# A change to a kernel

A Trainium2 kernel in raw Bass. Each change is traced through the code before it is run; then its result is given, and at the end why.

## The inputs

From the reference program:

~~~python
kernel_name = 'mk_vit_tower_d2_tok_img256_r4_e4b103'
~~~

The reference program's inputs, by name, type and shape:

~~~text
x: float32 [4, 3, 224, 224]
L0_tok_ln1_g: float32 [192]
L0_tok_ln1_b: float32 [192]
L0_tok_W1: float32 [192, 64]
L0_tok_b1: float32 [64]
L0_tok_ln2_g: float32 [64]
L0_tok_ln2_b: float32 [64]
L0_tok_Wp1: float32 [64, 64]
L0_tok_bp1: float32 [64]
L0_tok_lnp_g: float32 [64]
L0_tok_lnp_b: float32 [64]
L0_tok_Wp2: float32 [64, 64]
L0_tok_bp2: float32 [64]
L0_attn_wq: float32 [64, 64]
L0_attn_wk: float32 [64, 64]
L0_attn_wv: float32 [64, 64]
L0_attn_wa: float32 [64, 128]
L0_attn_wg: float32 [64, 64]
L0_attn_wo: float32 [64, 64]
L0_attn_gn_weight: float32 [64]
L0_attn_gn_bias: float32 [64]
L0_attn_bias: float32 [64]
L0_ffn_sW1: float32 [64, 64]
L0_ffn_sb1: float32 [64]
L0_ffn_sW2: float32 [64, 128]
L0_ffn_sb2: float32 [128]
L0_ffn_sW3: float32 [128, 64]
L0_ffn_sb3: float32 [64]
L0_ffn_eW1: float32 [4, 64, 128]
L0_ffn_eb1: float32 [4, 128]
L0_ffn_eW2: float32 [4, 128, 64]
L0_ffn_eb2: float32 [4, 64]
L0_ffn_eW3: float32 [4, 64, 64]
L0_ffn_eb3: float32 [4, 64]
L0_ffn_gW: float32 [64, 4]
L0_ffn_gb: float32 [4]
L1_attn_Q: float32 [8, 32, 64]
L1_attn_K: float32 [8, 32, 64]
L1_attn_VO: float32 [8, 64, 64]
L1_ffn_router_w: float32 [8, 64]
L1_ffn_w1: float32 [8, 64, 64]
L1_ffn_b1: float32 [8, 64]
L1_ffn_w2: float32 [8, 64, 64]
L1_ffn_b2: float32 [8, 64]
~~~

## The kernel

This version passes the check below. Parts that the changes do not touch are left out, as marked.

~~~python
from contextlib import ExitStack
import numpy as np
import concourse.bass as bass
from concourse import mybir
from concourse.alu_op_type import AluOpType as ALU
F32 = mybir.dt.float32
F32R = mybir.dt.float32r
ACT = mybir.ActivationFunctionType
AX = mybir.AxisListType
B, C, IMG, PS = 4, 3, 224, 8
NP = IMG // PS
TOK = NP * NP
HALF = TOK // 2
HCOL = NP // 2
D = 64
FEAT = C * PS * PS
KF = FEAT // 2
REP = 3
# ... lines 19 to 21 left out
REST = HALF % T
OROWS = D + REST
HEADS, R = 8, 32
# ... lines 25 to 35 left out
OJ, OC = 2, HCOL // 2
GROUPS = 7
class Tally:
    def __init__(self, start=0):
        self.n, self.reg = start, 0
    def one(self):
        self.n += 1
        return 1
# ... lines 44 to 48 left out
    before = {t: t.n for t in per}
# ... lines 50 to 57 left out
TABLE_A = [("ident", 128), ("w1_t", FEAT), ("c64", D), ("ln1_g", 2), ("ln1_b", 2), ("b1", 1),
           ("wp1_t", 128), ("wp2_t", 128), ("wo_t", 128), ("wp2", 128),
           ("wg", 128), ("wo", 128), ("sw1", 128), ("ew1", E0 * 128), ("ew2", E0 * D),
           ("ew3", E0 // 2 * D), ("sw2", 2 * 128), ("sw3", D), ("gw", R), ("eb3", 128),
           ("sel0", E0 * 128), ("gb", 2 * E0), ("idx0", E0),
           ("qk", 2 * 2 * 2 * 128), ("vo", HEADS * D), ("fold", D), ("e63", 1),
           ("ln2_g", 1), ("ln2_b", 1), ("bp1", 1),
           ("lnp_g", 1), ("lnp_b", 1), ("bp2", 1), ("gn_w", 1), ("gn_b", 1), ("abias", 1),
           ("sb1", 1), ("eb1", E0), ("sb2", 1), ("eb2", E0 // 2), ("sb3", 1)]
TABLE_B = [("ident", 128), ("center", 128), ("mean", 128), ("router", R), ("mw1", PAIRS * 128),
           ("mw2", PAIRS * D), ("mb2", 128), ("sel1", E1 * 128), ("idx1", E1), ("mb1", PAIRS)]
def columns(table):
    at, out = 0, {}
    for name, n in table:
        out[name] = (at, at + n)
        at += n
    return out, at
COLS_A, WIDTH_A = columns(TABLE_A)
EARLY_A = COLS_A["wp1_t"][0]
COLS_B, WIDTH_B = columns(TABLE_B)
def build(nc, x, table_a, table_b, out):
    ctx = ExitStack()
    with ctx:
        def sem(name):
            return ctx.enter_context(nc.semaphore(name))
        def sb(stack, name, shape, dt=F32):
            return stack.enter_context(nc.sbuf_tensor(name, shape, dt))
        wb = sb(ctx, "wb", [128, WIDTH_B])
        H = sb(ctx, "H", [128, B, HALF])
        xhat = sb(ctx, "xhat", [128, B, HALF])
        eps = sb(ctx, "eps", [128, 1])
        means = sb(ctx, "means", [128, R])
        spread = sb(ctx, "spread", [128, 128])
        VB = sb(ctx, "VB", [128, HEADS, 2 * D + 2])
# ... lines 92 to 94 left out
        mhl = sb(ctx, "mhl", [T, 2 * NT], F32R)
        mT = sb(ctx, "mT", [2 * NT, T], F32R)
        reg1 = ExitStack()
        state = sb(reg1, "state", [128, B, HALF])
        act = sb(reg1, "act", [128, B, HALF])
        sel0r = sb(reg1, "sel0r", [96, E0 // 2, 2, 128], F32R)
        eb3r = sb(reg1, "eb3r", [96, 2, 128], F32R)
# ... lines 102 to 107 stand in the diff
        biasc = sb(reg1, "biasc", [128, 3])
        ycol = sb(reg1, "ycol", [128, 1])
        patches = ExitStack()
        X = sb(patches, "X", [T, C, PS, IMG])
        xn = sb(patches, "xn", [T, 2, 4, FEAT])
        xT = sb(patches, "xT", [KF, 2, 2, 4 * T])
# ... lines 114 to 118 left out
        h1 = sb(reg1, "h1", [128, E0, 2, HALF])
        h2 = sb(reg1, "h2", [128, E0 // 2, 2, HALF])
        s1 = sb(reg1, "s1", [128, HALF])
        s2 = sb(reg1, "s2", [128, 2, HALF])
        gate0 = Gate(lambda n, shape, dt=F32: sb(reg1, n, shape, dt), E0)
        wT0 = sb(reg1, "wT0", [96, HALF], F32R)
        reg1.close()
        reg1 = ExitStack()
        QKH = sb(reg1, "QKH", [128, 2, B * 2, TOK], F32R)
        QKL = sb(reg1, "QKL", [128, 2, B * 2, TOK], F32R)
# ... lines 129 to 146 left out
        reg1.close()
        reg1 = ExitStack()
        sqm = sb(reg1, "sqm", [128, B, HALF])
        rsm = sb(reg1, "rsm", [128, HALF])
        wT1 = sb(reg1, "wT1", [96, B, HALF], F32R)
        mb2r = sb(reg1, "mb2r", [96, 2, 128], F32R)
        sel1r = sb(reg1, "sel1r", [96, PAIRS, 2, 128], F32R)
        gate1 = Gate(lambda n, shape, dt=F32: sb(reg1, n, shape, dt), E1)
        HX = sb(reg1, "HX", [128, B, HALF])
        g1 = sb(reg1, "g1", [128, B, PAIRS, 2, HALF])
        Y = sb(reg1, "Y", [128, B, HALF])
        OT = sb(reg1, "OT", [OJ * NP, B, 2, OC * D])
        reg1.close()
        P = ctx.enter_context(nc.psum_tensor("P", [128, 8, 512], F32))
        def bank(n, w=HALF):
            return P[:, n, 0:w]
        def A(name, rows=128):
            lo, hi = COLS_A[name]
            return wa[0:rows, lo:hi]
        def Bt(name, rows=128):
            lo, hi = COLS_B[name]
            return wb[0:rows, lo:hi]
        def col(name, n=0, rows=128):
            lo = COLS_A[name][0] + n
            return wa[0:rows, lo:lo + 1]
        def square_buf(S):
            return sqm if S == 5 else sq
        def rstd_buf(S):
            return rsm if S == 5 else rs
        TOK2, POOL3, GATE, MOE0, ATT, MOE1 = range(6)
        pixels_in, wa_in, wb_in = sem("pixels_in"), sem("wa_in"), sem("wb_in")
        xf_in = [sem(f"xf_in{b}") for b in range(B)]
        vec_step, act_step = sem("vec_step"), sem("act_step")
        pair_full, pair_done, turned_full, turned_done = sem("pair_full"), sem("pair_done"), sem("turned_full"), sem("turned_done")
        gate_full, gate_used, base_ready = sem("gate_full"), sem("gate_used"), sem("base_ready")
        out_full, out_done = sem("out_full"), sem("out_done")
        w1_full, w1_ready, wp1_full, wp1_ready = sem("w1_full"), sem("w1_ready"), sem("wp1_full"), sem("wp1_ready")
        eps_set, woy_ready, sel0_ready, sel1_ready = sem("eps_set"), sem("woy_ready"), sem("sel0_ready"), sem("sel1_ready")
# ... lines 185 to 190 stand in the diff
        main_full, silu_ready, h0_ready = sem("main_full"), sem("silu_ready"), sem("h0_ready")
        h_ready = sem("h_ready")
        rows_cleared = sem("rows_cleared")
        logits_out, logits_turned = sem("logits_out"), sem("logits_turned")
        logits_full, expo_in, expo_out, gates_ready = (sem("logits_full"), sem("expo_in"), sem("expo_out"),
                                                       sem("gates_ready"))
        hid_full, hid_done = sem("hid_full"), sem("hid_done")
        wbc_full, wbc_done, moe_full = sem("wbc_full"), sem("wbc_done"), sem("moe_full")
        qk_full, qk_hi, qk_lo = sem("qk_full"), sem("qk_hi"), sem("qk_lo")
        qk_raw, pool_hi, qk_split = sem("qk_raw"), sem("pool_hi"), sem("qk_split")
        xv_full, xv_done, ones_set = sem("xv_full"), sem("xv_done"), sem("ones_set")
        slot_in = [sem(f"slot_in{s}") for s in range(4)]
        value_in = [sem(f"value_in{s}") for s in range(4)]
        mrow_in = [sem(f"mrow_in{s}") for s in range(4)]
        max_full, max_done, mhl_ready = sem("max_full"), sem("max_done"), sem("mhl_ready")
        turn_full, turn_done = sem("turn_full"), sem("turn_done")
        st_full, exp_done, av_done, ctx_done = sem("st_full"), sem("exp_done"), sem("av_done"), sem("ctx_done")
        proj_full, proj_done = sem("proj_full"), sem("proj_done")
        added, summed, join_full = sem("added"), sem("summed"), sem("join_full")
        stored = [sem(f"stored{b}") for b in range(B)]
# ... lines 211 to 252 left out
        def half_in_loop(s, u, c):
            return HEAD_HALVES * s + 2 * u + c
        def last_in_bank(j):
            return 2 if j < 2 else RING
        def wait_centred(engine, S, b):
            if S == TOK2:
# ... lines 259 to 268 stand in the diff
            return {TOK2: 3, MOE0: 0}.get(S, 4)
        def rstd_bank(S, b):
            return bank(4 + b if S == TOK2 else b) if S != MOE0 else rows_bank(S, b)
        def main_bank(S, b):
            return bank((4 if S == GATE else 0) + (b + 1) % B)
        LN, EXP, SILU = "natural_log", "exp_and_others", "silu_and_others"
        rows = out.rearrange("b (k i h j cd) d -> b i k h j (cd d)", k=REP, i=NP, h=2, j=OJ)
        def store(queue, b, j):
            queue.wait_ge(out_done, 2 * b + 2)
            for k in range(REP):
                queue.dma_start(rows[b, :, k, :, j, :], OT[j * NP:(j + 1) * NP, b, :, :]).then_inc(stored[b], 16)
        @block.sync
        def _(sync):
# ... lines 282 to 285 left out
            sync.dma_start(wa[:, EARLY_A:WIDTH_A], table_a[:, EARLY_A:WIDTH_A]).then_inc(wb_in, 16)
            sync.dma_start(wb[:, :], table_b).then_inc(wb_in, 16)
            def features_in(b):
                sync.wait_ge(normed, 4 * ATT + b + 1)
                for h in range(2):
                    sync.dma_start(XF[:, b, h * HALF:(h + 1) * HALF],
                                   xhat[h * D:(h + 1) * D, b, :]).then_inc(xf_in[b], 16)
            def fill_stacks(i, s):
                rows = slice(s * R, (s + 1) * R)
                for dst, src in ((Qs[0:R, s, :], QKH[rows, 0, i, :]), (Qs[R:2 * R, s, :], QKH[rows, 0, i, :]),
                                 (Qs[2 * R:3 * R, s, :], QKL[rows, 0, i, :]),
                                 (Ks[0:R, s, :], QKH[rows, 1, i, :]), (Ks[R:2 * R, s, :], QKL[rows, 1, i, :]),
                                 (Ks[2 * R:3 * R, s, :], QKH[rows, 1, i, :])):
                    sync.dma_start(dst.bitcast(F32), src.bitcast(F32)).then_inc(slot_in[s], 16)
            def fill_values(b, group, s):
                sync.dma_start(XVs[:, s, :], XV[:, b, :, :].rearrange("p t d -> p (t d)")).then_inc(value_in[s], 16)
                sync.dma_start(VBs[:, s, :], VB[:, group * 4 + s, :]).then_inc(value_in[s], 16)
# ... lines 303 to 307 left out
            sync.wait_ge(qk_lo, 4)
            fill_stacks(0, 0)
            features_in(1)
            fill_stacks(0, 1)
            features_in(2)
            features_in(3)
# ... lines 314 to 319 stand in the diff
                fill_values(0, 0, s)
            rows_to_stack(0, 1)
            def heads(i, b, group):
                for s in range(4):
                    sync.wait_ge(st_full, HEAD_HALVES * (4 * i + s + 1))
                    fill_stacks(i + 1, s)
# ... lines 326 to 342 left out
        def _(scalar):
            scalar.dma_start(wa[:, 0:EARLY_A], table_a[:, 0:EARLY_A]).then_inc(wa_in, 16)
            steps = Tally()
# ... lines 346 to 348 left out
            def turned_patches(g, p):
                scalar.wait_ge(turned, g + 1)
                for k in range(2):
                    nc.scalar.activation(xT[:, p, k, :], P[0:KF, 2 * p + k, 0:4 * T], ACT.Identity,
                                         bias=col("ln1_b", k, KF), scale=col("ln1_g", k, KF)).then_inc(xT_ready, 1)
            def tokens_out(g, p):
                scalar.wait_ge(patch_full, g + 1)
                nc.scalar.activation(
                    state.rearrange("p b (j i) -> p b j i", i=NP)[:, :, bass.ds(2 * g, 2), :].rearrange("p b j i -> p j b i"),
                    P[:, 4 + p, 0:2 * T].rearrange("p (j i b) -> p j b i", j=2, b=B), ACT.Identity,
                    bias=b1c[:, :]).then_inc(t0_done, 1)
            nc.scalar.preload_act_table_set("sqrt_and_others")
# ... lines 361 to 367 left out
                deviations(g + 1, 1 - p)
                turned_patches(g, p)
                tokens_out(g - 1, 1 - p)
            def two(i):
                cycle(2 * i + 1, 1)
                cycle(2 * i + 2, 0)
# ... lines 374 to 386 stand in the diff
                nc.scalar.preload_act_table_set(EXP)
                scalar.wait_ge(act_step, steps.now())
                nc.scalar.activation(rstd_buf(S)[:, :], rstd_buf(S)[:, :], ACT.Exp, scale=-0.5).then_inc(rstd_ready, 1)
            norm(TOK2)
            norm(POOL3)
            nc.scalar.preload_act_table_set(SILU)
            for b in range(B):
                scalar.wait_ge(normed, 4 * POOL3 + b + 1)
                nc.scalar.activation(act[:, b, :], xhat[:, b, :], ACT.Silu, bias=col("lnp_b"), scale=col("lnp_g"))\
                  .then_inc(silu_ready, 1)
            norm(GATE)
            nc.scalar.preload_act_table_set(SILU)
            for b in range(B):
                scalar.wait_ge(main_full, 2 * B + b + 1)
                nc.scalar.activation(state[:, b, :], bank(b), ACT.Silu).then_inc(silu_ready, 1)
            norm(MOE0)
            def exponents(n):
                scalar.wait_ge(expo_in, n + 1)
                if n == 0:
                    nc.scalar.activation(gate0.ex, gate0.dif, ACT.Exp).then_inc(expo_out, 1)
                elif n == 1:
                    nc.scalar.activation(gate0.e21, gate0.d21, ACT.Exp).then_inc(expo_out, 1)
                else:
                    nc.scalar.activation(gate0.e21, gate0.d21, ACT.Tanh, scale=-0.5).then_inc(expo_out, 1)
            def hidden(key, dst, func, bias=None, rows=128, width=HALF):
                k = HID[key]
                scalar.wait_ge(hid_full, k + 1)
                nc.scalar.activation(dst, P[0:rows, k % 4, 0:width], func, **({} if bias is None else dict(bias=bias)))\
                  .then_inc(hid_done, 1)
            for b in range(B + 1):
                c = b - 1
                if b >= 1:
                    if c >= 1:
                        scalar.wait_ge(moe_full, c)
                    for p in range(E0 // 2):
                        for h in range(2):
                            hidden(("l2", c, p, h), h2[:, p, h, :], ACT.Relu, col("eb2", p))
                            if (c, p, h) == (0, 0, 1):
                                exponents(2)
                    for h in range(2):
                        hidden(("s2", c, h), s2[:, h, :], ACT.Relu, col("sb2"))
                if b < B:
                    hidden(("s1", b), s1[:, :], ACT.Relu, col("sb1"))
                for e in range(E0):
                    if e == ROWS_AT and b >= 1:
                        hidden(("wT", c), wT0[:, :], ACT.Copy, rows=96)
                    if b < B:
                        for h in range(2):
                            hidden(("l1", b, e, h), h1[:, e, h, :], ACT.Relu, col("eb1", e))
# ... lines 436 to 444 left out
            def project_raw(b, n):
                q, g = QK_ORDER[n]
                m = 4 * (b - 1) + n
                for h in range(2):
                    scalar.wait_ge(qk_full, 8 * b + 2 * n + h + 1)
                    nc.scalar.activation(QKL[:, q, 2 * b + g, h * HALF:(h + 1) * HALF].bitcast(F32),
                                         bank(LATER_RING[m % 2][h]), ACT.Copy).then_inc(qk_raw, 1)
# ... lines 452 to 461 left out
            def max_rows(i, s, place):
                n, at = place
                scalar.wait_ge(turn_full, 4 * i + s + 1)
                nc.scalar.activation(mT[:, :], P[0:2 * NT, n, at:at + T], ACT.Copy).then_inc(turn_done, 1)
            for j in range(LEAD):
                if j == 8:
                    max_rows(0, 0, FIRST_ROWS)
                if j in BETWEEN:
                    kind, *at = BETWEEN[j]
                    if kind == "qk":
                        project_raw(*at)
                    else:
                        values_out(*at)
# ... lines 475 to 479 left out
            def context_out(n, first):
# ... lines 481 to 483 left out
                nc.scalar.activation(CT[:, :], bank(6), ACT.Copy).then_inc(ctx_done, 1)
# ... lines 485 to 496 left out
            norm(MOE1)
            nc.scalar.preload_act_table_set("gelu_and_others")
            def gelu(m):
                scalar.wait_ge(pair_full, m + 1)
                n = hidden_pair(m)
                nc.scalar.activation(g1[:, m // PAIRS, m % PAIRS, :, :], P[:, n:n + 2, 0:HALF], ACT.Gelu,
                                     bias=Bt("mb1")[:, m % PAIRS:m % PAIRS + 1]).then_inc(pair_done, 1)
# ... lines 504 to 511 left out
                scalar.wait_ge(out_full, 2 * b + part + 1)
                nc.scalar.activation(OT[:, b, :, :].rearrange("p h (c d) -> p h c d", d=D)[:, :, c0:c1, :],
                                     P[0:OJ * NP, part, 0:(c1 - c0) * 128].rearrange("p (c h d) -> p h c d", h=2, d=D),
                                     ACT.Copy).then_inc(out_done, 1)
            for b in range(B):
                for part in range(2):
                    rows_out_of(b, part)
# ... lines 519 to 524 stand in the diff
                        k = 8 * (b - 1) + 2 * n + h
                        cols = (slice(None), q, 2 * b + g, slice(h * HALF, (h + 1) * HALF))
                        pool.wait_ge(qk_raw, k + 1)
                        nc.gpsimd.tensor_copy(QKH[cols], QKL[cols].bitcast(F32)).then_inc(pool_hi, 1)
                        pool.wait_ge(pool_hi, k + 1)
                        nc.gpsimd.tensor_tensor(QKL[cols], QKL[cols].bitcast(F32), QKH[cols].bitcast(F32), ALU.subtract)\
                          .then_inc(qk_split, 1)
            def add_head(b, h):
                pool.wait_ge(proj_done, HEADS * b + h + 1)
                if h == 0:
                    nc.gpsimd.tensor_copy(OUT[:, b, :], part[:, 0, :]).then_inc(added, 1)
                else:
                    pool.wait_ge(added, HEADS * b + h)
                    nc.gpsimd.tensor_tensor(OUT[:, b, :], OUT[:, b, :], part[:, h % HG % 3, :], ALU.add).then_inc(added, 1)
            for n in range(NH - 1):
                add_head(n // HEADS, n % HEADS)
            pool.wait_ge(join_full, 1)
            nc.gpsimd.memset(gate1.wsp[:, :, :].bitcast(F32), 0.0).then_inc(rows_cleared, 1)
            for b in range(B):
                pool.wait_ge(normed, 4 * MOE1 + b + 1)
                nc.gpsimd.tensor_tensor(HX[:, b, :], H[:, b, :], xhat[:, b, :], ALU.add).then_inc(base_ready, 1)
        @block.tensor
        def _(pe):
            def mm(dst, lhsT, rhs, start=True, stop=True, **more):
                return nc.tensor.matmul(dst, lhsT, rhs, start=start, stop=stop, **more)
            pe.wait_ge(wa_in, 16)
            w1_t = A("w1_t", D)
            for k in range(2):
                mm(P[0:KF, 7, k * D:(k + 1) * D], w1_t[:, k * KF:(k + 1) * KF], A("c64", D))
            for h in range(2):
                last = mm(P[h * D:(h + 1) * D, 7, FEAT:FEAT + 1], A("c64", D), A("b1", D))
            last.then_inc(w1_full, 1)
            def turn(g, p):
                pe.wait_ge(xn_ready, g + 1)
                for q in range(4):
                    for k in range(2):
                        last = nc.tensor.transpose(P[0:KF, 2 * p + k, q * T:(q + 1) * T], xn[:, p, q, k * KF:(k + 1) * KF],
                                                   A("ident", T)[:, 0:T])
# ... lines 563 to 575 left out
                turn(2 * i + 2, 0)
                project(2 * i + 1, 1)
            repeat(pe, 0, 3, {}, two)
            project(6, 0)
            def norm(S, source=None, count=None, meanwhile=None):
                if source is not None:
                    for b in range(B):
# ... lines 583 to 589 stand in the diff
                    for b in range(B):
                        meanwhile(b)
                pe.wait_ge(rstd_ready, S + 1)
                for b in range(B):
                    if S != TOK2:
                        pe.wait_ge(copied, B * (S - POOL3) + b + 1)
# ... lines 596 to 619 stand in the diff
            def token_rows(b):
                if b == B - 1:
                    pe.wait_ge(act_step, GATE + 1)
                mm(main_bank(GATE, b), A("wp2"), act[:, b, :]).then_inc(main_full, 1)
# ... lines 624 to 636 stand in the diff
                mm(main_bank(MOE0, b), woy[:, :], state[:, b, :]).then_inc(main_full, 1)
            norm(MOE0, meanwhile=gated_rows)
            def logits(weights, S):
                for b in range(B):
                    pe.wait_ge(normed, 4 * S + b + 1)
                    last = mm(P[b * R:(b + 1) * R, 4, 0:HALF], weights, xhat[:, b, :])
                last.then_inc(logits_full, 1)
            def turn_logits(gate, n):
                pe.wait_ge(logits_out, n)
                for ct in range(NGT):
                    last = nc.tensor.transpose(P[0:GT, 4, ct * 128:(ct + 1) * 128], gate.lt[:, ct * GT:(ct + 1) * GT], Bt("ident"))
                last.then_inc(logits_turned, 1)
            def bank_of(key, first):
# ... lines 650 to 653 left out
                elif k < size:
                    pe.wait_ge(h_ready, B)
                return n
            def gate_rows(n, wsp, b, full):
                for ct in range(NGT):
                    last = nc.tensor.transpose(P[0:96, n, ct * GT:(ct + 1) * GT], wsp[:, ct * B + b, :].bitcast(F32),
                                               Bt("ident", GT)[:, 0:GT])
                last.then_inc(full, 1)
            ew2 = A("ew2").rearrange("p (e n) -> p e n", e=E0)
            ew3 = A("ew3").rearrange("p (e n) -> p e n", e=E0 // 2)
            sw2 = A("sw2").rearrange("p (h n) -> p h n", h=2)
            ew1 = A("ew1").rearrange("p (e n) -> p e n", e=E0)
            def shared_first(b):
                mm(bank(bank_of(("s1", b), 0)), A("sw1"), xhat[:, b, :]).then_inc(hid_full, 1)
            def first_layer(b, amid=None):
                for e in range(E0):
                    if e == ROWS_AT and amid is not None:
                        amid()
                    for h in range(2):
                        n, rows = bank_of(("l1", b, e, h), 0), slice(h * D, (h + 1) * D)
                        mm(bank(n), ew1[rows, e, :], xhat[rows, b, :]).then_inc(hid_full, 1)
# ... lines 675 to 681 left out
            def rows_of(b):
                if b == 0:
                    pe.wait_ge(gates_ready, 1)
                gate_rows(bank_of(("wT", b), 0), gate0.wsp, b, hid_full)
            def broadcast_gate(sel, rows, n):
                if n >= 2:
                    pe.wait_ge(wbc_done, n - 1)
                mm(bank(WBC_BANKS[n % 2]), sel, rows).then_inc(wbc_full, 1)
            logits(A("gw"), MOE0)
            shared_first(0)
            turn_logits(gate0, 1)
            first_layer(0)
            second_layer(0, 0)
            for b in range(B):
                second_layer(b, 1)
                pe.wait_ge(hid_done, HID["s1", b] + 1)
                for h in range(2):
                    rows = slice(h * D, (h + 1) * D)
                    mm(bank(bank_of(("s2", b, h), 0)), sw2[rows, h, :], s1[rows, :]).then_inc(hid_full, 1)
                if b + 1 < B:
                    shared_first(b + 1)
                    first_layer(b + 1, lambda: rows_of(b))
                else:
# ... lines 705 to 711 stand in the diff
                    pe.wait_ge(h_ready, B + b)
                for part in range(2):
                    mm(bank(7), eb3r[:, part, :], wT0[:, :], part == 0, False, skip_group_check=True)
                for h in range(2):
                    mm(P[h * D:(h + 1) * D, 7, 0:HALF], A("sw3"), s2[:, h, :], False, False, skip_group_check=True)
                for m in range(2, E0):
# ... lines 718 to 726 left out
            norm(ATT, h_ready, lambda b: B + b + 1)
            qk = A("qk").rearrange("p (q g h n) -> p q g h n", q=2, g=2, h=2)
            def project_pair(b, n):
                q, g = QK_ORDER[n]
                m = 4 * (b - 1) + n
                for h in range(2):
# ... lines 733 to 742 left out
                    rows = slice(h * D, (h + 1) * D)
                    mm(bank(banks[h]), qk[rows, q, g, h, :], xhat[rows, b, :]).then_inc(qk_full, 1)
            def turn_values(b):
# ... lines 746 to 752 left out
                for t in range(NT):
                    last = nc.tensor.transpose(P[0:T, XV_BANK, t * D:(t + 1) * D], XF[:, b, t * T:(t + 1) * T],
                                               Bt("ident", D)[:, 0:D])
                last.then_inc(xv_full, 1)
            pe.wait_ge(normed, 4 * ATT + 1)
            for n in range(4):
                project_pair(0, n)
            pe.wait_ge(normed, 4 * ATT + B)
# ... lines 761 to 774 left out
            def max_turn(i, s, place):
                n, at = place
                pe.wait_ge(mhl_ready, 4 * i + s + 1)
                nc.tensor.transpose(P[0:2 * NT, n, at:at + T], mhl[:, :].bitcast(F32), Bt("ident", T)[:, 0:T]).then_inc(turn_full, 1)
# ... lines 779 to 850 left out
            for b in range(B):
                if b < B - 1:
                    pe.wait_ge(added, HEADS * (b + 1))
# ... lines 854 to 859 left out
                for h in range(2):
                    own = slice(h * D, h * D + REST)
# ... lines 862 to 866 left out
            def hidden_layer(m):
                if m >= 2:
                    pe.wait_ge(pair_done, m - 1 if m <= 3 * PAIRS else m)
                for h in range(2):
                    rows = slice(h * D, (h + 1) * D)
# ... lines 872 to 935 left out
        def _(vector):
            steps = Tally()
            def own():
                vector.wait_ge(vec_step, steps.now())
            nc.vector.memset(eps[:, :], EPS).then_inc(eps_set, 1)
            nc.vector.memset(VB[:, :, :], 0.0).then_inc(vec_step, steps.one())
            nc.vector.memset(means[:, :], 0.0).then_inc(vec_step, steps.one())
# ... lines 943 to 946 left out
            def stats(g, p):
                for q in range(4):
                    nc.vector.bn_stats(bst[:, p, q, :], pixels(g, q)).then_inc(vec_step, steps.one())
# ... lines 950 to 953 left out
            def apply(g, p):
                vector.wait_ge(sd_ready, g + 1)
                nc.vector.reciprocal(ri[:, p, :], sd[:, p, :]).then_inc(vec_step, steps.one())
                own()
                for q in range(4):
                    last = nc.vector.tensor_scalar(xn[:, p, q, :].rearrange("p (r w) -> p r w", w=PS), pixels(g, q),
                                                   mv[:, p, q, 0:1], ri[:, p, q:q + 1], ALU.subtract, ALU.mult)
# ... lines 961 to 966 left out
            own()
# ... lines 968 to 977 left out
                cycle(2 * i + 2, 0)
            repeat(vector, 0, 2, {steps: 10}, two)
            cycle(5, 1)
            apply(6, 0)
            def split_weights(hi, lo, w):
                nc.vector.tensor_copy(hi, w).then_inc(vec_step, steps.one())
# ... lines 984 to 996 stand in the diff
                for b in range(B):
# ... lines 998 to 1037 stand in the diff
                    nc.vector.tensor_scalar(H[:, b, :], main_bank(GATE, b), col("bp2"), None, ALU.add).then_inc(h0_ready, 1)
            def gate_out():
                vector.wait_ge(h0_ready, B)
                for b in range(B):
                    vector.wait_ge(main_full, 3 * B + b + 1)
                    nc.vector.scalar_tensor_tensor(H[:, b, :], main_bank(MOE0, b), col("abias"), H[:, b, :], ALU.add, ALU.add)\
                      .then_inc(h_ready, 1)
            norm(GATE, tokenizer_out)
            norm(MOE0, gate_out)
            def tt(o, a, b_, op):
                nc.vector.tensor_tensor(o, a, b_, op).then_inc(vec_step, steps.one())
                own()
            def reduce(o, a, op):
                nc.vector.tensor_reduce(o, a, AX.X, op).then_inc(vec_step, steps.one())
                own()
            def copy_logits(gate, n):
                vector.wait_ge(logits_full, n)
                nc.vector.tensor_copy(gate.lt[:, :], bank(4)).then_inc(logits_out, 1)
            def gating():
                N, E = B * NGT * 2, E0
                gate, idx = gate0, A("idx0", GT).unsqueeze(1).broadcast_to([GT, N, E])
# ... lines 1059 to 1062 left out
                tt(gate.a.rearrange("p (n h) e -> p n (h e)", h=2), lg, A("gb", GT).unsqueeze(1).broadcast_to([GT, N // 2, 2 * E]), ALU.add)
# ... lines 1064 to 1066 left out
                nc.vector.scalar_tensor_tensor(gate.s1[:, :, :], gate.dif, 0.0, idx, ALU.is_equal, ALU.mult)                  .then_inc(vec_step, steps.one())
                own()
                reduce(gate.m[:, :], gate.s1[:, :, :], ALU.max)
                tt(gate.s1[:, :, :], gate.s1[:, :, :], over(gate.m), ALU.is_equal)
                nc.vector.scalar_tensor_tensor(gate.p[:, :, :], gate.s1[:, :, :], -1e30, gate.dif, ALU.mult, ALU.add)                  .then_inc(vec_step, steps.one())
                own()
# ... lines 1073 to 1076 left out
                reduce(gate.v1[:, :], gate.ex, ALU.add)
                nc.vector.reciprocal(gate.v1[:, :], gate.v1[:, :]).then_inc(vec_step, steps.one())
                own()
                vector.wait_ge(expo_out, 2)
                nc.vector.scalar_tensor_tensor(gate.d21, gate.e21, -1.0, gate.v1[:, :], ALU.add, ALU.mult).then_inc(expo_in, 1)
                tt(gate.s2[:, :, :], gate.s2[:, :, :], idx, ALU.mult)
                reduce(gate.m[:, :], gate.s2[:, :, :], ALU.max)
                tt(gate.s2[:, :, :], gate.s2[:, :, :], over(gate.m), ALU.is_equal)
                vector.wait_ge(expo_out, 3)
                nc.vector.tensor_scalar(gate.v1[:, :], gate.e21, 0.5, 0.5, ALU.mult, ALU.add).then_inc(vec_step, steps.one())
                nc.vector.tensor_scalar(gate.v2[:, :], gate.e21, -0.5, 0.5, ALU.mult, ALU.add).then_inc(vec_step, steps.one())
                own()
                tt(gate.s1[:, :, :], gate.s1[:, :, :], over(gate.v1), ALU.mult)
# ... lines 1090 to 1095 stand in the diff
                nc.vector.tensor_tensor(lo, w, hi.bitcast(F32), ALU.subtract).then_inc(gates_ready, 1)
            copy_logits(gate0, 1)
            gating()
            def times_gate(n, buf):
                vector.wait_ge(wbc_full, n + 1)
                nc.vector.tensor_tensor(buf, bank(WBC_BANKS[n % 2]), buf, ALU.mult).then_inc(wbc_done, 1)
            for b in range(B):
# ... lines 1103 to 1105 left out
                nc.vector.scalar_tensor_tensor(H[:, b, :], bank(7), col("sb3"), H[:, b, :], ALU.add, ALU.add)\
                  .then_inc(h_ready, 1)
            norm(ATT)
            for n, (q, g) in enumerate(QK_ORDER):
                for h in range(2):
                    cols = (slice(None), q, g, slice(h * HALF, (h + 1) * HALF))
                    vector.wait_ge(qk_hi, 2 * n + h + 1)
                    nc.vector.tensor_tensor(QKL[cols], bank(FIRST_RING[n % 2][h]), QKH[cols].bitcast(F32), ALU.subtract)\
                      .then_inc(qk_lo, 1)
            def row_max(i, s, t, c, n):
                vector.wait_ge(max_full, HEAD_HALVES * (4 * i + s) + 2 * t + c + 1)
                nc.vector.tensor_reduce(mx[:, s % 2, c, t:t + 1], bank(n)[0:T, :], AX.X, ALU.max)\
                  .then_inc(max_done, 1)
            def minus_max(i, s, turns):
                vector.wait_ge(max_done, 14 * (4 * i + s) + 14)
                nc.vector.tensor_tensor(mxf[:, :], mx[:, s % 2, 0, :], mx[:, s % 2, 1, :], ALU.max).then_inc(vec_step, steps.one())
                own()
                if not (isinstance(turns, int) and turns == 0):
                    vector.wait_ge(turn_full, turns)
                nc.vector.tensor_scalar(mhl[:, 0:NT], mxf[:, :], -1.0, None, ALU.mult).then_inc(vec_step, steps.one())
                own()
                nc.vector.scalar_tensor_tensor(mhl[:, NT:2 * NT], mxf[:, :], -1.0, mhl[:, 0:NT].bitcast(F32),
                                               ALU.mult, ALU.subtract).then_inc(mhl_ready, 1)
            def divide(i, s, first=False):
                got = P[0:OROWS, OUT_BANK, 0:NT * (D + 1)].rearrange("p (t d) -> p t d", d=D + 1)
                vector.wait_ge(proj_full, 4 * i + s + 1)
                nc.vector.reciprocal(zi[:, :], got[:, :, D]).then_inc(vec_step, steps.one())
                own()
                if s == 3:
                    vector.wait_ge(added, 4 * i + 1)
                elif s == 0 and not first:
                    vector.wait_ge(added, 4 * i)
                nc.vector.tensor_tensor(part[:, s % 3, :].rearrange("p (t d) -> p t d", d=D), got[:, :, 0:D],
                                        zi[:, :].unsqueeze(2).broadcast_to([OROWS, NT, D]), ALU.mult).then_inc(proj_done, 1)
# ... lines 1140 to 1161 left out
            nc.vector.tensor_tensor(OUT[:, B - 1, :], OUT[:, B - 1, :], part[:, 0, :], ALU.add).then_inc(summed, 1)
            for b in range(B):
                vector.wait_ge(join_full, b + 1)
                nc.vector.tensor_tensor(H[:, b, :], bank(2 + b), H[:, b, :], ALU.add).then_inc(h_ready, 1)
            def operands():
                nc.vector.tensor_copy(sel1r[:, :, :, :], Bt("sel1", 96).rearrange("p (e h n) -> p e h n", e=PAIRS, h=2))\
                  .then_inc(sel1_ready, 1)
                split_weights(mb2r[:, 0, :], mb2r[:, 1, :], Bt("mb2", 96)).then_inc(sel1_ready, 1)
            norm(MOE1, operands)
            copy_logits(gate1, 2)
            def route():
# ... lines 1173 to 1178 left out
                nc.vector.tensor_copy(gate.p.rearrange("p (n h) e -> p n (h e)", h=2), lg).then_inc(vec_step, steps.one())
# ... lines 1180 to 1182 left out
                nc.vector.scalar_tensor_tensor(gate.s1[:, :, :], gate.p[:, :, :], 0.0, idx, ALU.is_equal, ALU.mult)\
                  .then_inc(vec_step, steps.one())
# ... lines 1185 to 1187 left out
                nc.vector.scalar_tensor_tensor(gate.p[:, :, :], gate.s1[:, :, :], -1e30, gate.p[:, :, :], ALU.mult, ALU.add)\
                  .then_inc(vec_step, steps.one())
# ... lines 1190 to 1197 left out
                nc.vector.tensor_scalar(gate.v1[:, :], gate.e21, 0.5, 0.5, ALU.mult, ALU.add).then_inc(vec_step, steps.one())
                nc.vector.tensor_scalar(gate.v2[:, :], gate.e21, -0.5, 0.5, ALU.mult, ALU.add).then_inc(vec_step, steps.one())
# ... lines 1200 to 1206 left out
                nc.vector.tensor_copy(hi, w).then_inc(vec_step, steps.one())
# ... lines 1208 to 1213 left out
            def block_sum(b):
# ... lines 1215 to 1217 left out
                nc.vector.tensor_tensor(Y[:, b, :].rearrange("p (c j i) -> p c j i", c=OC, j=OJ),
                                        bank(MOE1_BANKS[b % 2]).rearrange(order, c=OC, j=OJ),
                                        HX[:, b, :].rearrange(order, c=OC, j=OJ), ALU.add).then_inc(h_ready, 1)
            for m in range(B * PAIRS):
# ... lines 1222 to 1224 left out
                nc.vector.tensor_tensor(g1[:, b, p, :, :], P[:, n:n + 2, 0:HALF], g1[:, b, p, :, :], ALU.mult).then_inc(gate_used, 1)
# ... lines 1226 to 1238 left out
        self.wsp = tile(f"gate{E}_wsp", [GT, B * NGT, 96], F32R)
def kernel(**inputs):
# ... lines 1241 to 1287 left out
    fold = np.eye(D, dtype=np.float32)
# ... lines 1289 to 1312 left out
    table_b = table(COLS_B, WIDTH_B, common | {
        "router": padded(diag(moe1["router_w"].T)), "mw1": stacked(moe1["w1"].transpose(1, 0, 2)),
        "mw2": moe1["w2"].reshape(PAIRS, 128, D).transpose(1, 0, 2), "mb2": gate_biases(moe1["b2"]),
        "sel1": pair_selectors(E1), "idx1": np.tile(np.arange(E1, 0, -1, dtype=np.float32), (128, 1)),
# ... lines 1317 to 1324 left out
~~~

## The check

Each version is built for the chip and then run in the instruction-level simulator with its race detector on. The run must end, and the outputs must be finite and agree with the reference within bounds. A version can fail by a data race, a semaphore race, a deadlock, NaN or inf, wrong values, a read of memory that it has not written, or a refusal by the build. The simulator fills memory that was never written with NaN and refuses most reads of bytes that still belong to an earlier tile.

## Change 1, to the kernel above

~~~diff
--- before.py
+++ after.py
@@ -102,6 +102,7 @@
         woy = sb(reg1, "woy", [128, 128])
         w1c = sb(reg1, "w1c", [KF, 2, D])
         wp1c = sb(reg1, "wp1c", [128, 128])
+        wp1g = sb(reg1, "wp1g", [128, 128])
         wp2c = sb(reg1, "wp2c", [128, 128])
         woyc = sb(reg1, "woyc", [128, 128])
         b1c = sb(reg1, "b1c", [128, 1])
@@ -185,6 +186,7 @@
         stats_ready, sd_ready, xn_ready = sem("stats_ready"), sem("sd_ready"), sem("xn_ready")
         turned, xT_ready, patch_full, t0_done = sem("turned"), sem("xT_ready"), sem("patch_full"), sem("t0_done")
         vo_full, vb_ready = sem("vo_full"), sem("vb_ready")
+        bias_in, bias_full, rows0_cleared = sem("bias_in"), sem("bias_full"), sem("rows0_cleared")
         means_set, copied, rstd_full = sem("means_set"), sem("copied"), sem("rstd_full")
         centred, squared, var_full, rstd_ready, normed = (sem("centred"), sem("squared"), sem("var_full"),
                                                           sem("rstd_ready"), sem("normed"))
@@ -259,10 +261,14 @@
                 engine.wait_ge(t0_done, GROUPS)
             elif S == POOL3:
                 engine.wait_ge(main_full, b + 1)
+            elif S == MOE0:
+                engine.wait_ge(copied, B * (S - POOL3) + b + 1)
             else:
                 engine.wait_ge(centred, 4 * (S - GATE) + b + 1)
         def bias_of(S):
-            return biasc[:, S - POOL3:S - POOL3 + 1] if S in (POOL3, GATE, MOE0) else None
+            return biasc[:, S - POOL3:S - POOL3 + 1] if S in (POOL3, GATE) else None
+        def squared_by_vector(S):
+            return range(B // 2, B) if S == TOK2 else range(0)
         def rows_bank(S, b):
             return bank(4 + b if S == MOE0 else b)
         def var_bank(S):
@@ -314,6 +320,7 @@
             for s in range(2, 4):
                 fill_stacks(0, s)
             sync.wait_ge(xv_done, 1)
+            sync.wait_ge(vb_ready, 1)
             fill_values(0, 0, 0)
             rows_to_stack(0, 0)
             for s in range(1, 4):
@@ -374,13 +381,18 @@
             repeat(scalar, 0, 2, {}, two)
             cycle(5, 1)
             turned_patches(6, 0)
+            nc.scalar.preload_act_table_set(LN)
             tokens_out(5, 1)
             tokens_out(6, 0)
             def norm(S):
-                nc.scalar.preload_act_table_set(LN)
+                if S != TOK2:
+                    nc.scalar.preload_act_table_set(LN)
                 for b in range(B):
+                    if b in squared_by_vector(S):
+                        continue
                     wait_centred(scalar, S, b)
-                    nc.scalar.activation(square_buf(S)[:, b, :], state[:, b, :] if S == TOK2 else rows_bank(S, b), ACT.Square,
+                    rows = state[:, b, :] if S == TOK2 else xhat[:, b, :] if S == MOE0 else rows_bank(S, b)
+                    nc.scalar.activation(square_buf(S)[:, b, :], rows, ACT.Square,
                                          **({} if bias_of(S) is None else dict(bias=bias_of(S)))).then_inc(squared, 1)
                 scalar.wait_ge(var_full, S + 1)
                 nc.scalar.activation(rstd_buf(S)[:, :], bank(var_bank(S)), ACT.Ln, bias=eps[:, :]).then_inc(act_step, steps.one())
@@ -519,6 +531,8 @@
             store(scalar, B - 1, 1)
         @block.gpsimd
         def _(pool):
+            pool.wait_ge(t0_done, GROUPS)
+            nc.gpsimd.memset(gate0.wsp[:, :, :].bitcast(F32), 0.0).then_inc(rows0_cleared, 1)
             for b in range(1, B):
                 for n, (q, g) in enumerate(QK_ORDER):
                     for h in range(2):
@@ -583,7 +597,7 @@
                         pe.wait_ge(source, count(b))
                         mm(bank(b), Bt("center"), H[:, b, :]).then_inc(centred, 1)
                 for b in range(B):
-                    pe.wait_ge(squared, B * S + b + 1)
+                    pe.wait_ge(squared, B * S + (b + 1 if not len(squared_by_vector(S)) else B))
                     last = mm(P[b * R:(b + 1) * R, var_bank(S), 0:HALF], means[:, :], square_buf(S)[:, b, :])
                 last.then_inc(var_full, 1)
                 if meanwhile is not None:
@@ -596,24 +610,31 @@
                     rows = slice(b * R, (b + 1) * R)
                     mm(rstd_bank(S, b), spread[rows, :], rstd_buf(S)[rows, :]).then_inc(rstd_full, 1)
             pe.wait_ge(wb_in, 32)
-            for h in range(2):
-                last = mm(P[h * D:(h + 1) * D, 0, 0:HEADS * D], A("fold", D), A("vo", D))
-            last.then_inc(vo_full, 1)
-            mm(P[:, 1, 0:128], A("wp1_t"), Bt("center"))
-            mm(P[:, 2, 0:128], A("wp2_t"), Bt("center"))
-            mm(P[:, 2, 128:256], A("wo_t"), Bt("center"))
-            for n, name in enumerate(("bp1", "bp2", "abias")):
-                last = mm(P[:, 1, 128 + n:129 + n], Bt("center"), col(name))
-            last.then_inc(wp1_full, 1)
+            def weights(b):
+                if b == 0:
+                    mm(P[:, 1, 0:128], A("wp1_t"), Bt("center"))
+                    for n, name in enumerate(("bp1", "bp2", "abias")):
+                        last = mm(P[:, 1, 128 + n:129 + n], Bt("center"), col(name))
+                    last.then_inc(wp1_full, 1)
+                elif b == 1:
+                    mm(P[:, 2, 0:128], A("wp2_t"), Bt("center"))
+                    mm(P[:, 2, 128:256], A("wo_t"), Bt("center")).then_inc(wp1_full, 1)
+                elif b == 2:
+                    pe.wait_ge(bias_in, 1)
+                    mm(P[:, 1, 131:132], wp1c[:, :], col("ln2_b")).then_inc(bias_full, 1)
+            def folded(b):
+                if b == 0:
+                    for h in range(2):
+                        last = mm(P[h * D:(h + 1) * D, 5, 0:HEADS * D], A("fold", D), A("vo", D))
+                    last.then_inc(vo_full, 1)
             pe.wait_ge(means_set, 1)
-            norm(TOK2)
-            pe.wait_ge(vb_ready, 1)
+            norm(TOK2, meanwhile=weights)
             pe.wait_ge(wp1_ready, 1)
+            for b in range(B):
+                pe.wait_ge(normed, 4 * TOK2 + b + 1)
+                mm(bank(b), wp1g[:, :], xhat[:, b, :]).then_inc(main_full, 1)
             pe.wait_ge(woy_ready, 1)
-            for b in range(B):
-                pe.wait_ge(normed, 4 * TOK2 + b + 1)
-                mm(bank(b), wp1c[:, :], xhat[:, b, :]).then_inc(main_full, 1)
-            norm(POOL3)
+            norm(POOL3, meanwhile=folded)
             for b in range(B):
                 pe.wait_ge(silu_ready, b + 1)
                 mm(bank(b), wp2c[:, :], act[:, b, :]).then_inc(centred, 1)
@@ -624,13 +645,11 @@
             norm(GATE, meanwhile=token_rows)
             for b in range(B):
                 pe.wait_ge(normed, 4 * GATE + b + 1)
-                mm(bank(b), A("wg"), xhat[:, b, :]).then_inc(main_full, 1)
+                mm(bank(b), A("wg"), act[:, b, :]).then_inc(main_full, 1)
             pe.wait_ge(h0_ready, B)
             for b in range(B):
-                mm(bank(4 + b), Bt("center"), H[:, b, :], True, False)
-            for b in range(B):
                 pe.wait_ge(silu_ready, B + b + 1)
-                mm(bank(4 + b), woyc[:, :], state[:, b, :], False, True).then_inc(centred, 1)
+                mm(bank(4 + b), woyc[:, :], state[:, b, :]).then_inc(centred, 1)
             def gated_rows(b):
                 if b == B - 1:
                     pe.wait_ge(act_step, MOE0 + 1)
@@ -705,7 +724,7 @@
                     rows_of(b)
                 pe.wait_ge(hid_done, HID["wT", b] + 1)
                 if b == 0:
-                    pe.wait_ge(sel0_ready, 1)
+                    pe.wait_ge(sel0_ready, 2)
                 for m in range(2):
                     broadcast_gate(sel0r[:, 0, m, :], wT0[:, :], E0 * b + m)
                 if b >= 1:
@@ -984,13 +1003,21 @@
                 own()
                 return nc.vector.tensor_tensor(lo, w, hi.bitcast(F32), ALU.subtract)
             def norm(S, between=None):
+                for b in squared_by_vector(S):
+                    wait_centred(vector, S, b)
+                    nc.vector.tensor_tensor(square_buf(S)[:, b, :], state[:, b, :], state[:, b, :], ALU.mult).then_inc(squared, 1)
                 if S != TOK2:
                     for b in range(B):
-                        vector.wait_ge(squared, B * S + b + 1)
-                        if bias_of(S) is not None:
-                            ins = nc.vector.tensor_scalar(xhat[:, b, :], rows_bank(S, b), bias_of(S), None, ALU.add)
+                        if S == MOE0:
+                            vector.wait_ge(centred, 4 * (S - GATE) + b + 1)
+                            ins = nc.vector.scalar_tensor_tensor(xhat[:, b, :], rows_bank(S, b), biasc[:, 2:3], xhat[:, b, :],
+                                                                 ALU.add, ALU.add)
                         else:
-                            ins = nc.vector.tensor_copy(xhat[:, b, :], rows_bank(S, b))
+                            vector.wait_ge(squared, B * S + b + 1)
+                            if bias_of(S) is not None:
+                                ins = nc.vector.tensor_scalar(xhat[:, b, :], rows_bank(S, b), bias_of(S), None, ALU.add)
+                            else:
+                                ins = nc.vector.tensor_copy(xhat[:, b, :], rows_bank(S, b))
                         ins.then_inc(copied, 1)
                 if between is not None:
                     between()
@@ -998,40 +1025,40 @@
                     if S != TOK2:
                         vector.wait_ge(copied, B * (S - POOL3) + b + 1)
                     vector.wait_ge(rstd_full, B * S + b + 1)
-                    ins = nc.vector.tensor_tensor(xhat[:, b, :], (state if S == TOK2 else xhat)[:, b, :], rstd_bank(S, b), ALU.mult)
-                    if S == TOK2:
-                        ins.then_inc(vec_step, steps.one())
-                        own()
-                        ins = nc.vector.tensor_scalar(xhat[:, b, :], xhat[:, b, :], col("ln2_g"), col("ln2_b"), ALU.mult, ALU.add)
-                    ins.then_inc(normed, 1)
-            def first_operands():
-                vector.wait_ge(wb_in, 32)
-                own()
-                nc.vector.tensor_copy(means[:, 0:2], Bt("mean")[:, 0:128:D]).then_inc(vec_step, steps.one())
-                for h in range(2):
-                    last = nc.vector.tensor_copy(spread[h * D:(h + 1) * D, :], Bt("sel1", D)[:, 0:128])
-                last.then_inc(means_set, 1)
+                    nc.vector.tensor_tensor((act if S == GATE else xhat)[:, b, :], (state if S == TOK2 else xhat)[:, b, :],
+                                            rstd_bank(S, b), ALU.mult).then_inc(normed, 1)
+            def weights():
+                vector.wait_ge(wp1_full, 1)
+                nc.vector.tensor_copy(wp1c[:, :], P[:, 1, 0:128]).then_inc(bias_in, 1)
+                nc.vector.tensor_scalar(wp1g[:, :], P[:, 1, 0:128], col("ln2_g"), None, ALU.mult)
+                vector.wait_ge(wp1_full, 2)
+                nc.vector.tensor_copy(wp2c[:, :], P[:, 2, 0:128])
+                vector.wait_ge(bias_full, 1)
+                nc.vector.tensor_copy(biasc[:, :], P[:, 1, 128:131]).then_inc(vec_step, steps.one())
+                nc.vector.tensor_scalar(ycol[:, :], col("gn_w"), 0.0, col("gn_b"), ALU.mult, ALU.add).then_inc(vec_step, steps.one())
+                own()
+                nc.vector.tensor_tensor(biasc[:, 0:1], biasc[:, 0:1], P[:, 1, 131:132], ALU.add).then_inc(wp1_ready, 1)
+                nc.vector.tensor_scalar(woy[:, :], A("wo"), ycol[:, :], None, ALU.mult)
+                nc.vector.tensor_scalar(woyc[:, :], P[:, 2, 128:256], ycol[:, :], None, ALU.mult).then_inc(woy_ready, 1)
+            def later_operands():
                 vector.wait_ge(vo_full, 1)
                 for h in range(2):
                     part_ = slice(h * D, (h + 1) * D)
                     at = h * (D + 1)
-                    nc.vector.tensor_copy(VB[part_, :, at:at + D], P[part_, 0, 0:HEADS * D].rearrange("p (e d) -> p e d", d=D))
+                    nc.vector.tensor_copy(VB[part_, :, at:at + D], P[part_, 5, 0:HEADS * D].rearrange("p (e d) -> p e d", d=D))
                     last = nc.vector.tensor_copy(VB[part_, :, at + D], wa[part_, COLS_A["e63"][0]:COLS_A["e63"][1]].broadcast_to([D, HEADS]))
                 last.then_inc(vb_ready, 1)
-                vector.wait_ge(wp1_full, 1)
-                nc.vector.tensor_copy(wp1c[:, :], P[:, 1, 0:128])
-                nc.vector.tensor_copy(wp2c[:, :], P[:, 2, 0:128])
-                nc.vector.tensor_copy(biasc[:, :], P[:, 1, 128:131]).then_inc(wp1_ready, 1)
-                nc.vector.tensor_scalar(ycol[:, :], col("gn_w"), 0.0, col("gn_b"), ALU.mult, ALU.add).then_inc(vec_step, steps.one())
-                own()
-                nc.vector.tensor_scalar(woy[:, :], A("wo"), ycol[:, :], None, ALU.mult)
-                nc.vector.tensor_scalar(woyc[:, :], P[:, 2, 128:256], ycol[:, :], None, ALU.mult).then_inc(woy_ready, 1)
                 nc.vector.tensor_copy(sel0r[:, :, :, :], A("sel0", 96).rearrange("p (e h n) -> p e h n", e=E0 // 2, h=2))\
                   .then_inc(sel0_ready, 1)
-                nc.vector.memset(gate0.wsp[:, :, :].bitcast(F32), 0.0).then_inc(vec_step, steps.one())
-                split_weights(eb3r[:, 0, :], eb3r[:, 1, :], A("eb3", 96))
-            norm(TOK2, first_operands)
-            norm(POOL3)
+                split_weights(eb3r[:, 0, :], eb3r[:, 1, :], A("eb3", 96)).then_inc(sel0_ready, 1)
+            vector.wait_ge(wb_in, 32)
+            own()
+            nc.vector.tensor_copy(means[:, 0:2], Bt("mean")[:, 0:128:D]).then_inc(vec_step, steps.one())
+            for h in range(2):
+                last = nc.vector.tensor_copy(spread[h * D:(h + 1) * D, :], Bt("sel1", D)[:, 0:128])
+            last.then_inc(means_set, 1)
+            norm(TOK2, weights)
+            norm(POOL3, later_operands)
             def tokenizer_out():
                 for b in range(B):
                     vector.wait_ge(main_full, B + b + 1)
@@ -1090,6 +1117,7 @@
                 tt(gate.s2[:, :, :], gate.s2[:, :, :], over(gate.v2), ALU.mult)
                 tt(gate.p[:, :, :], gate.s1[:, :, :], gate.s2[:, :, :], ALU.add)
                 w = gate.p.rearrange("p (n h) e -> p n (h e)", h=2)
+                vector.wait_ge(rows0_cleared, 1)
                 hi, lo = gate.wsp[:, :, 0:2 * E], gate.wsp[:, :, 32:32 + 2 * E]
                 nc.vector.tensor_copy(hi, w).then_inc(vec_step, steps.one())
                 own()
~~~

### Trace

1. Hunks in order.
- SBUF `wp1g`; semaphores `bias_in`, `bias_full`, `rows0_cleared`.
- `wait_centred`: MOE0 waits on `copied`. `bias_of` drops MOE0. `squared_by_vector(TOK2)` gives b = 2, 3.
- Sync waits on `vb_ready` before `fill_values`.
- Scalar: the LN preload moves; TOK2 squares only b = 0, 1; the MOE0 square reads `xhat`.
- Pool: `memset(gate0.wsp)` after `t0_done`.
- PE: TOK2 waits `squared >= 4`; `weights` (banks 1, 2) and `folded` (bank 5) become `meanwhile`; the POOL3 input uses `wp1g`; `wg` reads `act`; `center @ H` into banks 4..7 is removed; `sel0_ready` target 2.
- Vector: TOK2 squares; MOE0 `xhat = bank + biasc[2] + xhat`; GATE output goes to `act`; `weights` and `later_operands` replace `first_operands`; a wait on `rows0_cleared`.

2. Semaphore `squared` in TOK2. Scalar adds 2 and Vector adds 2. Can a mix meet a wait early? PE waits `B*0 + B = 4` on every trip, the sum of all four. For POOL3, Scalar's increments 5..8 follow `main_full`, which PE raises after passing its wait at 4. Vector's waits 5..8 are then met by one sequence of increments. `sq[:, b]` slices are disjoint per engine. Vector's read of `state` sits behind `wait_ge(t0_done, GROUPS)`. The question closes at the wait for 4.

3. Deadlock in TOK2. Vector raises `means_set`, then its squares. PE raises `var_full`, `wp1_full` 1 (b=0), 2 (b=1), then waits `bias_in` (b=2). Vector raises `bias_in` after `wp1_full >= 1` only. `bias_full` follows, PE goes on to `rstd_ready` and `rstd_full`. Vector finishes `weights`, raises `normed`. Each wait has its increment earlier in another stream, so no cycle forms. `vb_ready` and both `sel0_ready` increments come from `later_operands`, which needs only `vo_full`.

4. Bank 1 in `weights`. PE b=0 writes `P[:,1,0:131]` and raises `wp1_full`. Vector then issues:
- `tensor_copy(wp1c, P[:,1,0:128]).then_inc(bias_in, 1)`
- `tensor_scalar(wp1g, P[:,1,0:128], col("ln2_g"), None, mult)` with no increment.

PE at b=2 has `pe.wait_ge(bias_in, 1)` and then `mm(P[:,1,131:132], wp1c, col("ln2_b"))`. Is the second Vector read of bank 1 ordered before that matmul? `bias_in` fires when the copy completes. At that moment the `wp1g` instruction is next on Vector and starts reading bank 1, all 128 partitions. PE has already issued b=1 into bank 2 and is released by the same event, so it writes bank 1, column 131, all 128 partitions (M = 128 from `wp1c`). No printed semaphore follows the `wp1g` read before that matmul; the next Vector increment is `vec_step`, behind `bias_full`. The columns differ (0:128 against 131), but the Trainium skill, page "PSUM — Partial Sum Buffer", states that two engines on one bank and quadrant collide even at disjoint columns and that guarding goes by bank, not address. This is an unordered TensorE write against a VectorE read in bank 1, present on every schedule.

5. Other bank 1 and 2 accesses. `biasc` copy from `P[:,1,128:131]` and the add from `P[:,1,131:132]` come after `bias_full`; `start=True` clears bits only, so columns 128:131 keep data. `own()` separates the `biasc` copy from the add. `wp2c` and `woyc` read bank 2 behind `wp1_full >= 2`. PE then overwrites banks 0..3 with `wp1g @ xhat[b]`, and `woy_ready` is now waited for after that loop. For b=2, PE waits `normed >= 3`, raised by a Vector instruction issued after the `woyc` read. The skill's PSUM page calls the VectorE queue strict FIFO and "VectorE: DVE Perf Modes" says a next op does not start until the pipe empties, though that page warns this is no visibility fence; here the concern is a completed read, covered by a later semaphore. Earlier use of banks 1, 2 by `turned_patches(6,0)` precedes `tokens_out(6,0)` on Scalar, and `t0_done` leads through `squared` to PE. Variance is in bank 3 and rstd in 4..7, apart from banks 1 and 2.

6. `folded` in bank 5. TOK2's rstd for b=1 used bank 5; Vector's read raised `normed` 2, which PE waited on. POOL3 variance is bank 4, rstd banks 0..3. Vector reads bank 5 behind `vo_full`. The next writer is `main_bank(GATE,0) = 4+1 = 5`, reached after `silu_ready`, after `normed` 5, after `later_operands` on Vector. The removed `pe.wait_ge(vb_ready, 1)` guarded bank 0, no longer used for this.

7. Folding `ln2`. `wp1c.T @ (g*x + b) + bias = (g*wp1c).T @ x + wp1c.T @ b + bias`; `g` scales the contraction partitions as `wp1g` does. Whether `xhat` of TOK2 has another reader needing the affine lies in left-out lines; the printed reader is that matmul alone.

8. `act` in GATE. Vector writes `act[b]` behind `rstd_full`, which PE raises after `token_rows` read `act[0..3]`; matmuls complete in program order by the skill's PSUM page. PE reads `act[b]` behind `normed >= 8+b+1`. `xhat` keeps the centred rows plus `biasc[:,1]`, which is `center @ (wp2 act + bp2) = center @ H`, so the MOE0 sum equals the removed accumulation plus `biasc[:,2]`. Counts: `centred` 5..8 for MOE0, `copied` 9..12 as Scalar's waits `4*2+b+1`. One PSUM input per instruction. Variance bank 0 was read by the Silu of b=0, covered by `silu_ready >= 5`. Bank 4+b against `tokenizer_out` reads: `h0_ready >= B` is kept.

9. `gate0.wsp` memset on Pool. It reuses the bytes of the `patches` tiles if that stack closes in lines 114 to 118, which are left out. `t0_done = 7` follows the last project, the last turn and the last `apply`, so `X`, `xn`, `xT` are finished. Vector waits `rows0_cleared` before writing `hi`, `lo`. SBUF only, legal for GpSimd. The moved `sq` lifetime is unchanged.

10. LN preload before `tokens_out`: Identity, Square and Ln then run under `natural_log`; cheap functions are in every set per "ScalarE: Activation LUTs". `wp1g` adds 512 bytes per partition; the total cannot be formed from the printed lines.

11. Weighing. Counts, values and the memset close. The one open item is step 4: `bias_in` hangs on the `wp1c` copy, while the following `wp1g` read of bank 1 overlaps PE's write of `P[:,1,131:132]`. It arises in the TOK2 norm, and the forecast is a PSUM bank conflict reported as a data race.

Verdict before the run: it fails with a data race (chance of passing: 14 in 100).

### Result

The version failed with a data race.

~~~text
PsumBankConflict: PSUM bank conflict (core 0): PE WRITE(P) and the earlier DVE READ(P) both use PSUM bank 1, partitions 0-31, and nothing orders them: the earlier instruction is DVE instruction #105 and engine PE is only synchronized with DVE instructions through #104.
Prior Instruction I-4120 : DVE TensorScalarPtr out=[dt.float32@wp1g_set:[[128, 128], [1, 128]]] in=[dt.float32@P_set+512:[[4096, 128], [1, 128]], dt.float32@wa_set+4786:[[4804, 128], [1, 1]]] op0=AluOpType.mult reverse0=False op1=AluOpType.bypass reverse1=False apply_transpose=False is_tensor_scalar_addr=False is_scalar_tensor_tensor=False is_tensor_tensor_scan=False negate_second_output=False 
Current Instruction I-1784 :  PE Matmult wait:S[bias_in]>=1 out=[dt.float32@P_set+643:[[4096, 128], [1, 1]]] in=[dt.float32@wa_set+4787:[[4804, 128], [1, 1]], dt.float32@wp1c_set:[[128, 128], [1, 128]]] start_tensor_calc=True stop_tensor_calc=True tile_size=(128, 128) tile_position=(0, 0)  update:S[bias_full]++1
~~~

## Trying a fix

Step 4 found this fault. DVE instruction #105 (I-4120) is the `wp1g` read of bank 1; PE matmul I-1784 writes column 131 on `bias_in` >= 1, which covers only #104, the `wp1c` copy. The increment has to follow the last read before that matmul.

~~~diff
--- before.py
+++ after.py
@@ -1030,6 +1030,6 @@
             def weights():
                 vector.wait_ge(wp1_full, 1)
-                nc.vector.tensor_copy(wp1c[:, :], P[:, 1, 0:128]).then_inc(bias_in, 1)
-                nc.vector.tensor_scalar(wp1g[:, :], P[:, 1, 0:128], col("ln2_g"), None, ALU.mult)
+                nc.vector.tensor_copy(wp1c[:, :], P[:, 1, 0:128])
+                nc.vector.tensor_scalar(wp1g[:, :], P[:, 1, 0:128], col("ln2_g"), None, ALU.mult).then_inc(bias_in, 1)
                 vector.wait_ge(wp1_full, 2)
                 nc.vector.tensor_copy(wp2c[:, :], P[:, 2, 0:128])
~~~

With `bias_in` on the `wp1g` instruction, the matmul into column 131 follows both Vector reads of bank 1, and the earlier `wp1c` write is covered in queue order, as the kernel does with `last.then_inc`. The count stays 1 and the instruction waits on nothing new, so no deadlock arises. The later reads of bank 1 stay behind `bias_full`. The remaining risk is a second fault further on, in the `act` rerouting, the `wsp` memset over reused bytes, or left-out lines. Chance of passing: 83 in 100.

The patched version passed the check.

The run confirms that PE's wait on `bias_in` now covers both VectorE reads of bank 1, and that no second fault shows in the check; the patched version was not run on a chip. The patch cures the fault with the count still 1. It gives up only the overlap of the column-131 matmul with the `wp1g` read, which bank 1 does not allow. No other printed place needs the same mending.

## Why change 1 failed

The rule comes from the message and agrees with the Trainium skill, page "PSUM — Partial Sum Buffer": two engines' accesses to one bank and quadrant need an order between them, even at disjoint columns. Before the change, all of PE's bank 1 writes preceded `wp1_full`, and its next write there waited on `wp1_ready`, raised by the `biasc` copy, Vector's last read of the bank.

A chip would be harmed when the two overlap in time: that page reports `PSUM_COLLISION`, status 1004, and mostly wrong data for the colliding reader, here `wp1g`.

The trace in hindsight. Step 4 decided it and holds. Step 5 was false in one detail: `turned_patches(6, 0)` reads `P[0:KF, 2 * p + k, ...]` with p = 0, that is banks 0 and 1, not banks 1 and 2; bank 2 is read by the calls with p = 1, which come earlier on ScalarE, so the ordering that the step drew still holds. Step 7 (other readers of the TOK2 `xhat`), step 9 (bytes shared by `gate0.wsp` and the `patches` tiles) and step 10 (the SBUF total, Square and Identity under `natural_log`) rested on left-out lines or on a general statement. The patched version keeps those lines, and the late `woy_ready` wait of step 5, unchanged, so these doubts are settled for the simulator check only. The trace named no second fault, and the run showed none.

To carry over. When a change adds a matmul into spare columns of a PSUM bank that VectorE or ScalarE reads or writes, check that the semaphore PE waits on is raised by that engine's last access to the bank before the matmul, or by an instruction ordered after that access, not by an earlier one; disjoint columns in the same bank and quadrant give no protection.
